# A change to a kernel

A Trainium2 kernel in raw Bass. Each change is traced through the code before it is run; then its result is given, and at the end why.

## The kernel

This version passes the check below. Parts that the changes do not touch are left out, as marked.

~~~python
import numpy as np
import concourse.bass as bass
import concourse.mybir as mybir
from concourse.alu_op_type import AluOpType as ALU
F32 = mybir.dt.float32
BF16 = mybir.dt.bfloat16
I32 = mybir.dt.int32
ACT = mybir.ActivationFunctionType
X = mybir.AxisListType.X
P = 128
B, L, D = 2, 1024, 128
T = B * L
NT = T // P
NTB = L // P
BLK = 512
NB = T // BLK
TPB = BLK // P
# ... lines 18 to 23 left out
class Arena:
    def __init__(self, nc, words):
        self.t, self.words, self.top = nc.alloc_sbuf_tensor("arena", [P, words], F32), words, 0
# ... lines 27 to 41 left out
class Count:
    def __init__(self, nc, name):
        self.sem, self.n = nc.alloc_semaphore(name), 0
    def on(self, instruction, by=1):
        instruction.then_inc(self.sem, by)
        self.n += by
        return self.n
class Core:
# ... lines 50 to 52 left out
        self.own_dve, self.own_act, self.own_pool = (Count(nc, "own_" + n) for n in ("dve", "act", "pool"))
# ... lines 54 to 72 left out
    def load(self, name, source, shape, dtype=F32):
        self.loads.on(self.sp.dma_start(self.sb(name, shape, dtype)[:], source), 16)
def dve_step(c, instruction):
    c.own_dve.on(instruction)
    c.dve.wait_ge(c.own_dve.sem, c.own_dve.n)
def norm_stats(c, x, n):
    dve, own, bn, mv = c.dve, c.own_dve, c.mem["bn"], c.mem["mv"]
    for t in range(n * TPB, (n + 1) * TPB):
        own.on(dve.bn_stats(bn[:, t, :], x[:, t, :]))
    dve.wait_ge(own.sem, own.n)
    for t in range(n * TPB, (n + 1) * TPB):
        own.on(dve.bn_aggr(mv[:, t, :], bn[:, t, :]))
def norm_roots(c, eps):
    dve, own, mv, rs = c.dve, c.own_dve, c.mem["mv"], c.mem["rs"]
# ... lines 87 to 96 left out
    pe, ps, k, xn, ident = c.pe, c.psum, c.turn, c.mem["xn"], c.mem["ident"]
# ... lines 98 to 104 left out
def norm_act(c, banks, out_at, blocks=range(NB)):
    act, ps, k, rs = c.act, c.psum, c.turn, c.mem["rs"]
# ... lines 107 to 109 left out
    for b in blocks:
        act.wait_ge(c.sem("n_turned"), NB * k + b + 1)
        act.copy(out_at(b), ps[:, banks[b % len(banks)], :]).then_inc(c.sem("n_xnt"), 1)
# ... lines 113 to 124 left out
    pe, ps, S = c.pe, c.psum, c.sem
# ... lines 126 to 132 left out
def route_pe(c, name, top):
    pe, ps, s, S = c.pe, c.psum, c.mem, c.sem
# ... lines 135 to 137 left out
    chosen = s["sel" if top == 2 else "first"][:].rearrange("p t e -> p (t e)")
    pe.matmul(ps[:, 3, 0:NT * NE], s["earlier"][:], chosen, start=True, stop=True)
    pe.matmul(ps[:, 4, 0:NT * NE], s["ones"][:], chosen, start=True, stop=True).then_inc(S(name + "_counted"), 1)
    step = 2 * TPB
    for q in range(0, TC, step):
        pe.wait_ge(S(name + "_lane"), q // step + 1)
        pe.wait_ge(S(name + "_carry"), q // step + 1)
        for k in range(q, q + step):
# ... lines 146 to 148 left out
def route_act(c, name):
    c.act.wait_ge(c.sem(name + "_gap"), 1)
    c.act.activation(c.mem["l2"][:], c.mem["l2"][:], ACT.Exp).then_inc(c.sem(name + "_gexp"), 1)
def route_dve(c, name, bias, top):
    s, dve, own, ps, S = c.mem, c.dve, c.own_dve, c.psum, c.sem
# ... lines 154 to 156 left out
    lo, eq, first, second, pick, l1, l2, best = (s[v] for v in ("lo", "eq", "first", "second", "pick", "l1", "l2", "best"))
# ... lines 158 to 160 left out
    if bias is not None:
# ... lines 162 to 172 left out
    masks = [first]
    if top == 1:
        largest(lo, l1, first).then_inc(S(name + "_chosen"), 1)
        dve.wait_ge(S(name + "_chosen"), 1)
    else:
        masks.append(second)
        dve_step(c, largest(lo[:], l1, first))
        dve_step(c, dve.scalar_tensor_tensor(pick[:], first[:], -3e38, lo[:], ALU.mult, ALU.add))
        dve_step(c, largest(pick[:], l2, second))
        dve.tensor_tensor(s["sel"][:], first[:], second[:], ALU.add).then_inc(S(name + "_chosen"), 1)
        dve.tensor_tensor(l2[:], l2[:], l1[:], ALU.subtract).then_inc(S(name + "_gap"), 1)
    dve.wait_ge(c.own_pool.sem, c.filled)
    before, total = ps[:, 3, 0:NT * NE], ps[:, 4, 0:NT * NE]
# ... lines 186 to 188 left out
    step = 1
    while step <= NT:
        dve_step(c, dve.tensor_tensor(b[:, NT:2 * NT + 1, :], a[:, NT:2 * NT + 1, :],
                                      a[:, NT - step:2 * NT + 1 - step, :], ALU.add))
        a, b, step = b, a, 2 * step
    count = a[:, 2 * NT, :].unsqueeze(2).broadcast_to([P, NE, NT])
    more, tiles, begin, end, below = (s[n] for n in ("more", "tiles", "begin", "end", "below"))
    dve_step(c, dve.tensor_tensor(more[:], count, s["mult"][:].unsqueeze(1).broadcast_to([P, NE, NT]), ALU.is_gt))
# ... lines 197 to 200 left out
    own.on(dve.tensor_tensor(end[:], begin[:], tiles[:], ALU.add))
    dve_step(c, dve.tensor_scalar(begin[:], begin[:], float(P), None, ALU.mult))
# ... lines 203 to 205 left out
    for k, mask in enumerate(masks):
        own.on(dve.tensor_tensor(pick2[:, k], row[:], mask[:], ALU.mult))
# ... lines 208 to 210 left out
    own.on(dve.tensor_scalar(whole[:, 1], whole[:, 0], 7, None, ALU.logical_shift_right))
    dve_step(c, dve.tensor_scalar(whole[:, 0], whole[:, 0], P - 1, None, ALU.bitwise_and))
    own.on(dve.tensor_copy(s["tile_b"][:], whole[:, 1]))
# ... lines 214 to 217 left out
    step = 2 * TPB
    groups = [slice(q, q + step) for q in range(0, TC, step)]
    for r in groups:
        dve.tensor_tensor(at_tile[:, r, :], flat(s["tile_b"])[:, r].unsqueeze(2).broadcast_to([P, step, n]),
                          s["tiles_b"][:].unsqueeze(1).broadcast_to([P, step, n]), ALU.is_equal).then_inc(S(name + "_tile"), 1)
    for r in groups:
        dve.tensor_tensor(at_lane[:, r, :], flat(s["lane_b"])[:, r].unsqueeze(2).broadcast_to([P, step, P]),
                          s["lanes_b"][:].unsqueeze(1).broadcast_to([P, step, P]), ALU.is_equal).then_inc(S(name + "_lane"), 1)
    after, owner, expert = s["after"], s["owner"], s["expert"]
# ... lines 227 to 230 left out
    dve.tensor_scalar(expert[:], owner[:], float(NE - 1), None, ALU.min).then_inc(S(name + "_owned"), 1)
# ... lines 232 to 235 left out
    own.on(dve.tensor_scalar(s["source"][:], tok[:], -1.0, 0.0, ALU.add, ALU.max))
# ... lines 237 to 240 left out
def route_pool(c, name, top):
    s, pool, S = c.mem, c.pool, c.sem
    n, step, values = width_of(top), 2 * TPB, s["values"]
    for q in range(0, top * NT, step):
        r = slice(q, q + step)
        pool.wait_ge(S(name + "_tile"), q // step + 1)
        pool.tensor_tensor(s["carry"][:, r], s["at_tile"][:, r, :].unsqueeze(2).broadcast_to([P, step, 2, n]),
                           values[:, :, r].rearrange("p c k -> p k c").unsqueeze(3).broadcast_to([P, step, 2, n]),
# ... lines 249 to 266 left out
    pe, ps, m, S = c.pe, c.psum, c.mem, c.sem
# ... lines 268 to 306 left out
def experts_dve(c, name, top, gated, x=None):
    dve, ps, m, S = c.dve, c.psum, c.mem, c.sem
# ... lines 309 to 316 left out
    for s in range(n + 3):
# ... lines 318 to 336 left out
        if not gated and s in BIAS_STEPS:
            at = slice(BIAS_STEPS[s] * TPB, (BIAS_STEPS[s] + 1) * TPB)
            for of, by in ((c.mem["xn"], m["f1_bo"]), (x, m["f1_beta"])):
                c.own_dve.on(dve.tensor_tensor(of[:, at, :], of[:, at, :], by[:].unsqueeze(1).broadcast_to([P, TPB, D]), ALU.add))
def experts_act(c, name, top, gated):
    act, ps, m, S = c.act, c.psum, c.mem, c.sem
# ... lines 343 to 345 left out
    for s in range(n + 2):
# ... lines 347 to 353 left out
        if g.there:
            act.wait_ge(hturned, g.t + 1)
            act.copy(ht[:], ps[:, 4, :]).then_inc(hcopied, 1)
def experts_pool(c, name, top, src, dst):
    pool, m, S = c.pool, c.mem, c.sem
# ... lines 359 to 408 left out
def sorted_memory(c, w, top, up):
# ... lines 410 to 412 left out
    for name, shape in (("lo", [P, NT, NE]), ("wide", [P, NT, 32]), ("eq", [P, NT, NE]), ("best", [P, NT]),
                        ("first", [P, NT, NE]), ("second", [P, NT, NE]), ("sel", [P, NT, NE]), ("pick", [P, NT, NE]),
# ... lines 415 to 432 left out
    c.own_pool.on(c.pool.memset(c.mem["ones"][:], 1.0))
    for name in ("scan0", "scan1"):
        c.own_pool.on(c.pool.memset(c.mem[name][:], 0.0))
# ... lines 436 to 452 left out
    dve, own, S = c.dve, c.own_dve, c.sem
# ... lines 454 to 473 left out
def ffn0_act(c):
# ... lines 475 to 479 left out
    for n in range(NB):
        for k in (1, 0):
            c.act.wait_ge(c.sem(f"f0_back{n}{k}"), 16)
            for t in range(n * TPB, (n + 1) * TPB):
                z = c.act.activation(back[:, k, t, :], back[:, k, t, :], ACT.Identity, scale=g[:, k, t:t + 1])
# ... lines 485 to 512 left out
def ffn1_dve(c, x):
    m, dve, own, S = c.mem, c.dve, c.own_dve, c.sem
# ... lines 515 to 524 left out
    def statistics(n):
        dve.wait_ge(S("f1_summed"), n + 1)
        for t in range(n * TPB, (n + 1) * TPB):
            own.on(dve.bn_stats(bn[:, t, :], y[:, t, :]))
        dve.wait_ge(own.sem, own.n)
        for t in range(n * TPB, (n + 1) * TPB):
            own.on(dve.bn_aggr(mv[:, t, :], bn[:, t, :]))
        dve.wait_ge(own.sem, own.n)
        at = slice(n * TPB, (n + 1) * TPB)
        dve.tensor_scalar(rs[:, at], mv[:, at, 1], 1e-12, None, ALU.add).then_inc(S("f1_var"), 1)
# ... lines 535 to 547 left out
    statistics(0)
    statistics(1)
    scales(0)
    statistics(2)
    scales(1)
    statistics(3)
# ... lines 554 to 557 left out
def ffn1_act(c):
    m, act, S = c.mem, c.act, c.sem
# ... lines 560 to 562 left out
    def scaled(n):
        act.wait_ge(S("f1_summed"), n + 1)
        act.wait_ge(S("f1_off"), n + 1)
        for t in range(n * TPB, (n + 1) * TPB):
            z = act.activation(back[:, t, :], y[:, t, :], ACT.Identity, scale=rs[:, t:t + 1], bias=off[:, t:t + 1])
# ... lines 568 to 577 left out
    pool, m, S = c.pool, c.mem, c.sem
# ... lines 579 to 602 left out
    ffn1_pool(c)
def ffn1_layout(a, out):
    out["f1_rw"] = np.pad(a["L1_ffn_Wr"].T, ((0, 0), (0, 32 - NE)))
    out["f1_up"] = a["L1_ffn_W1"].transpose(1, 0, 2)
    out["f1_bias"] = a["L1_ffn_b1"]
    out["f1_down"] = a["L1_ffn_Wo"].reshape(FC, P, D).transpose(1, 0, 2).reshape(P, 1, F)
    out["f1_bo"], out["f1_gamma"], out["f1_beta"] = a["L1_ffn_bo"], a["L1_ffn_gamma"], a["L1_ffn_beta"]
NH, HD = 16, 8
NG = 4
HG = NH // NG
PAIRS = 7
KR = PAIRS * HD
KA = KR + 3
S1B = 64
QH = L // BLK
U = 2 * NTB
G = B * NG
TILES = 2 * U * G
AHEAD = 26
UNITS1 = ((1, 0), (1, 1), (0, 0), (0, 1), (1, 2), (1, 3), (0, 2), (0, 3))
DVE_UNITS = (1, 2)
NORM_BANKS = (3, 4, 5, 6)
FIRST = 3
# ... lines 626 to 631 stand in the diff
    c.sb("a1_q", [P, NG, HG, L], BF16)
    c.sb("a1_p", [P, 3 * HG, BLK])
    c.sb("a1_o", [P, B * NG * QH, BLK])
    c.mem["a1_t"] = c.mem["a1_o"][:, 8:16, :].rearrange("p (n k) t -> p n k t", k=2)
    c.sb("a1_mx", [P, 2, HG * 4])
    c.sb("a1_mn", [P, 2, HG * 4])
    c.sb("a1_mt", [P, 3, 32], BF16)
    c.sb("a1_ob", [P, 2, BLK])
    c.sb("a1_rd", [P, 2, BLK // 32])
def attn1_ahead(c):
    pool, at = c.pool, AHEAD_AT
    for name, shape, dtype in (("a1_k", [P, NG, HG, L], BF16), ("a1_va", [P, NTB, NH, 32], F32), ("a1_ms", [P, 3, 32], BF16)):
        c.mem[name] = c.arena.cut(at, shape, dtype)
        at += words_of(shape, dtype)
    two = float(np.frombuffer(np.array([0x3F803F80], np.uint32).tobytes(), np.float32)[0])
    pool_step(c, pool.memset(c.mem["a1_k"][32:64].rearrange("p g h t -> p (g h t)").bitcast(F32), two))
    pool_step(c, pool.memset(c.mem["a1_va"][:], 0.0))
    pool_step(c, pool.memset(c.mem["a1_va"][:, :, :, HD:HD + 1], 1.0))
    pool_step(c, pool.memset(c.mem["a1_ms"][:], 0.0))
def attn1_loads(c, w):
    at = TABLES_AT - 3076
    c.ahead = Count(c.nc, "ahead")
    for name, shape, whole in (("wq", [D, D], False), ("wqs", [D, D], False), ("wk", [D, D], False), ("wks", [D, D], False),
# ... lines 655 to 659 left out
        c.ahead.on(c.sp.dma_start(c.mem["a1_" + name][:], source.partition_broadcast(P) if whole else source), 16)
# ... lines 661 to 663 left out
def tiles_before(u):
    return [n for n in (2 * u + AHEAD, 2 * u + AHEAD + 1) if n < TILES]
def attn1_pe(c):
    pe, ps, m, S = c.pe, c.psum, c.mem, c.sem
    xnT, q, kk, va, pt, o = m["xnT"], m["a1_q"], m["a1_k"], m["a1_va"], m["a1_p"], m["a1_o"]
# ... lines 669 to 688 left out
    def max_half(n, half):
        g, qh, h, qt = tile_at(n)
        k, bank = g % NG, 3 + 2 * (n % 2)
        if half == 0:
            if n == 0:
                pe.wait_ge(S("a1_b6"), 1)
                pe.wait_ge(S("a1_first"), 3 * 16)
            if n == 1:
                pe.wait_ge(S("a1_b5"), 1)
            if n == 16:
                pe.wait_ge(S("a1_second"), 16)
            if n >= 32 and n % 32 == 0:
                pe.wait_ge(S(f"a1_one{g}"), 2 * 16)
            if n >= 2:
                pe.wait_ge(S("a1_red"), n - 1)
        rows = slice(S1B, S1B + KR)
        mm = pe.matmul(ps[:, bank + half, :], q[rows, k, h, (qh * 4 + qt) * P:(qh * 4 + qt + 1) * P],
                       kk[rows, k, h, half * BLK:(half + 1) * BLK], start=True, stop=True)
        if half == 1:
            mm.then_inc(S("a1_s1"), 1)
    def scores(u, h):
        st, qh, kb = u // U, u % U // NTB, u % NTB
        k, n = st % NG, u * HG + h
        if n == 0:
            pe.wait_ge(S("a1_b4"), 1)
            pe.wait_ge(S("a1_b7"), 1)
        if h == 0 and u % U == 0:
# ... lines 716 to 724 stand in the diff
        if kb == 0:
            pe.wait_ge(S("a1_va"), st + 1)
            if u >= NTB:
                pe.wait_ge(S("a1_o"), u // NTB)
        pe.wait_ge(S("a1_exp"), u * HG + HG)
        for h in range(HG):
            mm = pe.matmul(ps[32 * h:32 * h + 32, 7, :], va[:, kb, (st % NG) * HG + h, :],
                           pt[:, (u % 3) * HG + h, :], start=kb == 0, stop=kb == NTB - 1, skip_group_check=True)
# ... lines 733 to 738 stand in the diff
        mm.then_inc(S("a1_out"), 1)
    project(0)
    project(1)
    project(2)
    norm_pe(c, NORM_BANKS, (2, 3))
    project_v(0)
    project_v(1)
    project(3)
    project_v(2)
    project_v(3)
    for n in LATER:
        project(n)
    for n in range(AHEAD):
        max_half(n, 0)
        max_half(n, 1)
    for u in range(G * U):
        beside = tiles_before(u)
        for i, n in enumerate(beside or (None, None)):
            scores(u, 2 * i)
            if n is not None:
                max_half(n, 0)
            scores(u, 2 * i + 1)
            if n is not None:
# ... lines 762 to 766 left out
    values(G * U - 2)
    project_out(2)
    values(G * U - 1)
    project_out(3)
def attn1_dve(c, x):
    dve, own, ps, m, S = c.dve, c.own_dve, c.psum, c.mem, c.sem
# ... lines 773 to 777 left out
    def project(n):
# ... lines 779 to 782 left out
        own.on(dve.scalar_tensor_tensor(t[:, 0, :], ps[:, bank1, :], m["a1_bcol"][:, b1:b1 + 1],
# ... lines 784 to 795 left out
    def max_tile(n):
# ... lines 797 to 801 left out
        dve.tensor_reduce(mx[:, qh, h * 4 + qt:h * 4 + qt + 1],
                          ps[:, bank:bank + 2, :].rearrange("p a b -> p (a b)"), X, ALU.max).then_inc(S("a1_red"), 1)
# ... lines 804 to 816 left out
    for n in range(TILES):
# ... lines 818 to 820 left out
    max_rows(2 * G - 1)
    o, rd, halves, rows = m["a1_o"], m["a1_rd"], G * QH, m["xn"][:].rearrange("p t d -> p (t d)")
    def turn(n):
# ... lines 824 to 829 left out
        else:
            dve.wait_ge(S("a1_pv"), G * U)
            dve_step(c, dve.transpose(m["a1_ob"][:, k, :], ps[:, 7, :]))
        dve_step(c, dve.reciprocal(rd[:, k, :], ob[:, :, HD]))
        own.on(dve.tensor_tensor(oc[:, :, g * HD:(g + 1) * HD], ob[:, :, 0:HD],
                                 rd[:, k, :].unsqueeze(2).broadcast_to([P, BLK // 32, HD]), ALU.mult))
# ... lines 836 to 857 left out
def attn1_act(c):
    act, ps, m, S = c.act, c.psum, c.mem, c.sem
    pt, o = m["a1_p"], m["a1_o"]
    norm_act(c, NORM_BANKS, xnt_block(c), (0, 1))
    act.wait_ge(c.ahead.sem, c.ahead.n)
    def leading(n):
# ... lines 864 to 868 left out
        act.copy(m["a1_part"][:, n % 4, 0, :], m["a1_t"][:, n % 4, 0, :]).then_inc(S("a1_h0"), 1)
    def following(n):
# ... lines 871 to 874 left out
        act.copy(m["a1_part"][:, n % 4, 1, :], m["a1_t"][:, n % 4, 1, :]).then_inc(S("a1_h1"), 1)
    def biased(n):
# ... lines 877 to 882 left out
        for k, bank in enumerate(BANKS[n]):
# ... lines 884 to 886 left out
    def project_v(b):
        act.wait_ge(S("a1_vp"), b + 1)
        act.copy(m["a1_v"][:, b * TPB:(b + 1) * TPB, :], ps[:, 3 + b, :].rearrange("p (t d) -> p t d", d=D)).then_inc(S("a1_v"), 1)
    leading(0)
    following(0)
    leading(1)
    norm_act(c, NORM_BANKS, xnt_block(c), (2, 3))
    leading(2)
    following(1)
    following(2)
    project_v(0)
    project_v(1)
    leading(3)
    project_v(2)
    project_v(3)
    biased(6)
    biased(5)
    following(3)
    biased(4)
    biased(7)
    for n in (4, 5):
        leading(n)
        following(n)
    leading(6)
    for u in range(G * U):
        for h in range(HG):
            n = u * HG + h
# ... lines 914 to 920 stand in the diff
            leading(7)
        if u == 5:
            following(7)
        if u > 1 and u % NTB == 1:
            act.wait_ge(S("a1_pv"), u - 1)
            act.copy(o[:, u // NTB - 1, :], ps[:, 7, :]).then_inc(S("a1_o"), 1)
    table_ahead(c)
def pool_step(c, instruction):
    c.own_pool.on(instruction)
    c.pool.wait_ge(c.own_pool.sem, c.own_pool.n)
def attn1_pool(c, x):
    pool, own, m, S = c.pool, c.own_pool, c.mem, c.sem
    va, v, mx, mn, msp = m["a1_va"], m["a1_v"], m["a1_mx"], m["a1_mn"], m["a1_ms"]
    pool.wait_ge(c.ahead.sem, c.ahead.n)
    def subtract(n):
        k = 0 if n == 0 else n - 2
        t, part = m["a1_t"][:, n % 4], m["a1_part"][:, n % 4]
        pool.wait_ge(S("a1_h0"), n + 1)
        pool.tensor_tensor(t[:, 1, :], t[:, 0, :], part[:, 0, :], ALU.subtract).then_inc(S("a1_r1"), 1)
        pool.wait_ge(S("a1_r1"), k + 1)
        pool.wait_ge(S("a1_h1"), n + 1)
        pool.tensor_tensor(part[:, 2, :], t[:, 1, :], part[:, 1, :], ALU.subtract).then_inc(S("a1_r2"), 1)
        pool.wait_ge(S("a1_r2"), k + 1)
# ... lines 944 to 952 left out
    def values(st):
        k, b = st % NG, st // NG
        if st >= NG:
            pool.wait_ge(S("a1_pv"), (st - NG + 1) * U)
        at = slice(k * HG * HD, (k + 1) * HG * HD)
        pool.tensor_tensor(va[:, :, k * HG:(k + 1) * HG, 0:HD],
                           v[:, b * NTB:(b + 1) * NTB, at].rearrange("p t (h d) -> p t h d", d=HD),
                           m["a1_bv"][:, at].rearrange("p (h d) -> p h d", d=HD).unsqueeze(1).broadcast_to([P, NTB, HG, HD]),
                           ALU.add).then_inc(S("a1_va"), 1)
        pool.wait_ge(S("a1_va"), st + 1)
    def split_rows(e):
        k = e % 2
        pool.wait_ge(S("a1_red"), 16 * (e + 1))
# ... lines 966 to 988 left out
    for e in range(3, 2 * G):
        split_rows(e)
        if e >= 6 and e % 2 == 0 and e // 2 + 1 < G:
            values(e // 2 + 1)
def attn1_sp(c):
    nc, sp, m, S = c.nc, c.sp, c.mem, c.sem
    q, kk, mt = m["a1_q"], m["a1_k"], m["a1_mt"]
    scr = [nc.dram_tensor(f"scr_{n}", [NH, HD, PAIRS, T], BF16, kind="Internal").ap() for n in "qk"]
    scr_m = nc.dram_tensor("scr_m", [2, 3, HG * 4, 4, 32], BF16, kind="Internal").ap()
    def store(n, third, heads, sem):
# ... lines 999 to 1001 left out
        elif n in DVE_UNITS:
# ... lines 1003 to 1005 left out
        at = slice(heads[0] * HD, heads[1] * HD)
# ... lines 1007 to 1013 left out
    def load(what, base, k, at, to, sem):
        sp.dma_start((q, kk)[what][base:base + KR, k, :, to],
                     scr[what][k * HG:(k + 1) * HG, :, :, at].rearrange("h d r t -> (d r) h t")).then_inc(S(sem), 16)
# ... lines 1017 to 1020 left out
    def max_rows(e):
# ... lines 1022 to 1026 left out
        sp.dma_start(q[KR:KA, g % NG, :, qh * BLK:(qh + 1) * BLK],
                     scr_m[qh].rearrange("a (h t) r j -> a h (t r j)", h=HG)).then_inc(S(f"a1_mrow{qh}"), 16)
    block = [slice(b * BLK, (b + 1) * BLK) for b in range(QH)]
    first, others = (0, HG), (HG, NH)
    for n in range(FIRST):
        for third in range(3):
            store(n, third, first, "a1_sf")
# ... lines 1034 to 1059 left out
    for e in range(3, 2 * G):
# ... lines 1061 to 1064 left out
        if e % 2 == 1 and e // 2 + 3 < G:
# ... lines 1066 to 1068 left out
            sp.wait_ge(S("a1_pv"), U * (g - NG + 1))
            group(0, g, f"a1_two{g}")
    for qh in range(2):
        sp.wait_ge(S(f"a1_mrow{qh}"), 16 * G)
# ... lines 1073 to 1079 left out
def attn1_layout(a, out):
# ... lines 1081 to 1085 left out
    out["a1_wo"] = a["L1_attn_Wo"].T.reshape(NG, HG, HD, D).transpose(1, 0, 2, 3).reshape(D, D)
# ... lines 1087 to 1090 left out
    inv = (f(1.0) / f(10000.0) ** (np.arange(0, HD, 2, dtype=f) / f(HD))).astype(f)
    ang = np.repeat(np.arange(L, dtype=f)[:, None] * inv[None, :], 2, axis=1).T
    sign = np.where(np.arange(HD) % 2 == 0, f(-1), f(1))[:, None]
# ... lines 1094 to 1097 left out
NCH = L // CH
S6 = 6
PAD = 32
GR = NCH // 4
QT, KTOK, AT, TT, VBTOK, KBTOK = range(6)
EYE, WT, QS = 0, 1, 2
W_, SUO = (0, 5), ((1, 2), (3, 4))
ORD = (0, 2, 1, 3)
# ... lines 1106 to 1115 left out
FIRS = ((1, 0, 1), (2, 1, 2), (3, 3, 8))
UNITS = ((), (5, 1), (2, 0))
# ... lines 1118 to 1121 left out
KN, KB = AT, TT
# ... lines 1123 to 1127 left out
def attn0_memory(c, w, x_in):
    sp, x, S = c.sp, c.mem["x"], c.sem
    def first(name, source, shape):
# ... lines 1131 to 1135 left out
    first("a0_w3", w["a0_w3"], [D, 3, D])
# ... lines 1137 to 1142 left out
    first("a0_bw", w["a0_bw"], [D, D])
    first("a0_tapc", w["a0_tapc"], [D, 2, 4])
# ... lines 1145 to 1176 left out
    m["br"] = brf.rearrange("p (s t) -> p s t", s=S6)
    m["raw"] = (m["br"][:, 4, :], m["br"][:, 0, :])
# ... lines 1179 to 1186 left out
    m["xp"] = m["xnT"][:, 0:B * (L + 3)].rearrange("p (b t) -> p b t", b=B)
    m["xnd"] = m["xn"][:].rearrange("p t d -> p (t d)")
    m["prod"] = m["xnd"][:, 0:4 * HALF * HALF].rearrange("p (u i j) -> p u i j", u=4, i=HALF)
    m["rr"] = m["part"][:, 2:4, :]
    m["sbuf"] = a.take([P, 2, B, 3, CH])
    m["st"] = a.take([P, B, CH])
    m["uh"] = a.take([P, B, CH])
    end = a.top
    a.top = begin
    m["stt"] = a.take([P, NB, BLK])
    m["sqb"] = a.take([P, 2, BLK])
    m["fu"] = a.take([P, T])
    m["hg"] = a.take([P, T])
    m["expand"] = a.take([P, S6, D])
    m["fw1row"] = a.take([P, D])
    m["spread"] = a.take([P, S6, D], BF16)
    m["spread0"] = a.take([P, 3, D], BF16)
    m["rest0"] = a.take([P, D])
    m["ident_b"] = a.take([P, P], BF16)
    m["parts"] = a.take([P, NT, 3, 24], BF16)
    m["rest"] = a.take([P, NT, 24])
    m["turned"] = a.take([P, NB, BLK], BF16)
    c.expand, c.fw1row = w["a0_expand"], w["a0_fw1row"]
# ... lines 1210 to 1216 stand in the diff
    sp, m, S = c.sp, c.mem, c.sem
    v4, br = m["v4"], m["br"]
    sp.wait_ge(S("a0_vpad"), 1)
    for b in range(B):
        sp.wait_ge(S("a0_conv_out"), 2 * b + 2)
        for j in range(4):
            for g in range(H0):
                sp.dma_start(v4[32 * j:32 * j + 32, g, b, PAD + j:PAD + L],
                             br[32 * g:32 * g + 32, 5, b * L:b * L + L - j]).then_inc(S(f"a0_v4{b}"), 16)
    sp.wait_ge(S("a0_part"), NB)
    sp.dma_start(m["expand"][0:72], c.expand).then_inc(S("a0_expand"), 16)
    sp.dma_start(m["fw1row"][0:72], c.fw1row.partition_broadcast(72)).then_inc(S("a0_expand"), 16)
def attn0_pool(c):
    pool, m, S = c.pool, c.mem, c.sem
    v4, br, tmp, stt, fu, w1s, ttf = (m[n] for n in ("v4", "br", "tmp", "stt", "fu", "a0_w1s", "ttf"))
    pool.memset(v4[:, :, :, 0:PAD + 4], 0.0).then_inc(S("a0_vpad"), 1)
    pool.wait_ge(S("a0_q"), NB)
    pool_step(c, pool.memset(ttf, 0.0))
    for b in range(B):
        one = pool.memset(ttf[:, 2 * b * MAT:2 * b * MAT + CH * CH:CH + 1], 1.0)
    one.then_inc(S("a0_eyed"), 1)
    pool.wait_ge(c.loads.sem, c.loads.n)
    pool.wait_ge(S("a0_conv_out"), NB)
    for n in range(NB):
        pool.wait_ge(S("a0_qk"), 4 * (n // 2) + n % 2 + 1)
        pool.tensor_scalar(br[:, 0, block_sl(n)], br[:, 5, block_sl(n)], m["a0_fw1"][:, 0:1], None, ALU.mult).then_inc(S("a0_f1"), 1)
    pool.tensor_scalar(w1s[0:64], w1s[0:64], 1.0 / DK, None, ALU.mult).then_inc(S("a0_w1sc"), 1)
    pool.wait_ge(S("a0_w1sc"), 1)
    pool.tensor_scalar(w1s[96:128], w1s[96:128], float(DK - 1) ** -0.5, None, ALU.mult).then_inc(S("a0_w1sc"), 1)
# ... lines 1246 to 1269 left out
    for j in (0, 1):
        t, to = tmp[:, j], fu[:, block_sl(ORD[j])]
# ... lines 1272 to 1286 left out
def attn0_dve(c, x):
    dve, own, ps, m, S = c.dve, c.own_dve, c.psum, c.mem, c.sem
    bt, tt, op, br, raw, am, xnd, asub = (m[n] for n in ("bt", "tt", "op", "br", "raw", "am", "xnd", "asub"))
# ... lines 1290 to 1343 left out
    dve_step(c, dve.tensor_tensor(xnd, br[:, 5, :], bt, ALU.mult))
    for b in range(B):
        dve.transpose(op[:, :, b, VBTOK, :], xnd[:, b * L:(b + 1) * L].rearrange("p (n i) -> p n i", i=CH)).then_inc(S("a0_tok"), 1)
    g0, g1, g2 = (m["a0_tt"][:, k, :] for k in range(3))
    dve.scalar_tensor_tensor(g0, m["a0_temp"][:], -1.0, m["a0_temp"][:], ALU.mult, ALU.min).then_inc(S("a0_g0"), 1)
    dve.tensor_copy(sbuf[:, :, :, EYE, :].rearrange("p k b i -> p (k b) i"),
                    m["a0_diag"][:].unsqueeze(1).broadcast_to([P, 2 * B, CH])).then_inc(S("a0_begun"), 1)
    def chunks(flat, n):
        return flat[:, block_sl(n)].rearrange("p (n i) -> p n i", i=CH)
    def operand(n, slot):
        k = BLK // CH
        return op[:, n % 2 * k:n % 2 * k + k, n // 2, slot, :]
    def normalized(u):
        n, key = 2 * (u // 4) + u % 2, u % 4 < 2
        dve.wait_ge(S("a0_share"), u + 1)
        dve.tensor_tensor(operand(n, KN if key else QT), chunks(raw[key], n),
                          ps[:, SHARE[u % 4], :].rearrange("p (n i) -> p n i", i=CH), ALU.mult).then_inc(S("a0_qk"), 1)
    def weighted(n, u):
        dve.wait_ge(S("a0_qk"), u + 1)
        dve.tensor_tensor(operand(n, KB), operand(n, KN), chunks(bt, n), ALU.mult).then_inc(S("a0_kb"), 1)
    for b in range(B):
        normalized(4 * b)
        normalized(4 * b + 1)
        weighted(2 * b, 4 * b)
        weighted(2 * b + 1, 4 * b + 1)
# ... lines 1369 to 1377 stand in the diff
        prods = ps[:, PRODS[n % 3], 0:8 * CH].rearrange("p (n o i) -> p n o i", o=2, i=CH)
        own.on(dve.tensor_tensor(am[:, b, :, 4 * g:4 * g + 4].rearrange("p i n -> p n i"), prods[:, :, 1, :],
# ... lines 1380 to 1385 stand in the diff
    for b in range(B):
        own.on(dve.transpose(op[:, :, b, KBTOK, :], op[:, :, b, KB, :]))
    dve.wait_ge(S("a0_asub"), B)
    dve.wait_ge(S("a0_eyed"), 1)
    dve.wait_ge(S("a0_tok"), 2)
    asub_d, tt_d, prod = m["asub_d"], m["tt_d"], m["prod"]
    for i in range(1, HALF):
        dve_step(c, dve.tensor_tensor(prod[:, :, 0:i, 0:i], asub_d[:, :, i, 0:i].unsqueeze(2).broadcast_to([P, 4, i, i]),
                                      tt_d[:, :, 0:i, 0:i], ALU.mult))
        dve_step(c, dve.tensor_reduce(tt_d[:, :, 0:i, i], prod[:, :, 0:i, 0:i], X, ALU.add))
    zt = m["zt"]
    places = (xnd[:, 0:T // 2], xnd[:, T // 2:T], raw[0][:, T // 4:3 * T // 4])
    def multiplied(k, shape, first, second):
        rows, columns, depth = shape
        terms = places[k % 3][:, 0:rows * columns * depth].rearrange("p (i j k) -> p i j k", i=rows, j=columns)
        own.on(dve.tensor_tensor(terms, first.broadcast_to([P, rows, columns, depth]), second.broadcast_to([P, rows, columns, depth]), ALU.mult))
        return terms
    def lower(k):
        b, at = k % 2, k // 2 * QUART
        return multiplied(k, (QUART, HALF, HALF - at), asub[b][:, HALF:CH, at:HALF].unsqueeze(1),
                          tt[b][:, at:at + QUART, at:HALF].unsqueeze(2))
    def upper(k):
        b, at = k % 2, k // 2 * QUART
        return multiplied(k, (HALF, QUART, at + QUART), zt[:, b, :, 0:at + QUART].unsqueeze(2),
                          turned[:, b, at:at + QUART, 0:at + QUART].unsqueeze(1))
    def product(terms_of, out_of):
        terms, made, sums = terms_of(0), own.n, []
        for k in range(8):
# ... lines 1414 to 1418 left out
            sums.append(own.on(dve.tensor_reduce(out_of(k % 2, slice(k // 2 * QUART, k // 2 * QUART + QUART)), terms, X, ALU.add)))
            terms, made = following, later
    turned = m["a0_turned"]
    for b in range(B):
        own.on(dve.tensor_copy(turned[:, b], tt[b][:, HALF:CH, HALF:CH].rearrange("p k i -> p i k")))
# ... lines 1424 to 1431 left out
    delta = br[:, 4, :].rearrange("p (b n i) -> p b n i", b=B, i=CH)
# ... lines 1433 to 1492 left out
    def scaled(j):
        at = block_sl(ORD[j])
# ... lines 1495 to 1503 left out
    for j in range(NB):
        sl, t = block_sl(ORD[j]), tmp[:, j]
        for u, s in enumerate(BRANCH):
# ... lines 1507 to 1515 left out
            dve.tensor_tensor(to, br[:, s, sl], ps[:, WB[k % 3], :], ALU.mult).then_inc(S("a0_mul"), 1)
# ... lines 1517 to 1519 left out
            if u == 2 and j == 3:
                dve.wait_ge(S("a0_sum"), 2)
                first = block_sl(ORD[2])
                dve.tensor_tensor(fu[:, first], fu[:, first], tmp[:, 2, 1, :], ALU.add).then_inc(S("a0_fu"), 1)
# ... lines 1524 to 1534 left out
def attn0_act(c):
    act, own, ps, m, S = c.act, c.own_act, c.psum, c.mem, c.sem
    xp, z2, csum, raw, bt, br, sq, ab, rs, rr = (m[n] for n in ("xp", "z2", "csum", "raw", "bt", "br", "sq", "ab", "rs", "rr"))
# ... lines 1538 to 1541 left out
    def turned_rows(n):
        act.wait_ge(S("n_turned"), n + 1)
        at = n % 2 * BLK
        act.copy(xp[:, n // 2, 3 + at:3 + at + BLK], ps[:, SSUM[n % 2], :]).then_inc(S("n_xnt"), 1)
# ... lines 1546 to 1549 left out
    turned_rows(1)
    root(3)
    def convolved(n):
        act.wait_ge(S("a0_conv"), 8 * n + 8)
        own.on(act.activation(raw[1][:, block_sl(n)], csum[:, n % 2, 0, :], ACT.Silu))
        act.activation(br[:, 5, block_sl(n)], csum[:, n % 2, 1, :], ACT.Silu).then_inc(S("a0_conv_out"), 1)
        if n:
            act.wait_ge(S("a0_ss"), n)
        act.wait_ge(own.sem, own.n)
        act.activation(sq[:, 0, :], raw[1][:, block_sl(n)], ACT.Square)
        act.activation(sq[:, 1, :], raw[0][:, block_sl(n)], ACT.Square).then_inc(S("a0_sq"), 1)
    def projected(n):
        for s, bank in enumerate(CONV[n % 2][1:]):
            act.wait_ge(S("a0_kv"), 2 * n + s + 1)
            act.copy(z2[:, s, n // 2, 3 + n % 2 * BLK:3 + n % 2 * BLK + BLK], ps[:, bank, :]).then_inc(S("a0_z2"), 1)
    projected(0)
    for n in range(NB):
        bq, bk, _ = CONV[n % 2]
        if n < 2:
            turned_rows(n + 2)
        act.wait_ge(S("a0_q"), n + 1)
        own.on(act.activation(raw[0][:, block_sl(n)], ps[:, bq, :], ACT.Silu))
        if n < NB - 1:
            projected(n + 1)
# ... lines 1574 to 1579 stand in the diff
    act.wait_ge(own.sem, own.n)
    for b in range(B):
        act.activation(rr[:, b, :], ps[:, SSUM[b], :], ACT.Exp, scale=-0.5).then_inc(S("a0_norms"), 1)
    g0 = m["a0_tt"][:, 0, :]
    def softplus():
        act.wait_ge(S("a0_g0"), 1)
        act.activation(g0, g0, ACT.Exp).then_inc(S("a0_softplus"), 1)
        act.wait_ge(S("a0_softplus"), 1)
        act.activation(g0, g0, ACT.Ln, bias=1.0).then_inc(S("a0_softplus"), 1)
    def moments(k, s, n):
        if k >= 2:
# ... lines 1591 to 1599 stand in the diff
    def all_sums(n):
        act.wait_ge(S("a0_stat"), 5 * n + 5)
# ... lines 1602 to 1612 stand in the diff
            act.wait_ge(S("a0_share"), 2 * NB)
            all_sums(n - 1)
        act.wait_ge(S("a0_fir"), 3 * n + 2)
        moments(k + 2, 2, n)
        act.wait_ge(S("a0_f1"), n + 1)
        moments(k + 3, 0, n)
        if n == 0:
            softplus()
        filtered(n, 2)
    third(5 * NB - 1, NB - 1)
    all_sums(NB - 1)
    sbuf, op = m["sbuf"], m["op"]
    def begin_chunk(n):
        if n >= 2:
            act.wait_ge(S("a0_u"), (n - 1) * B)
        act.copy(sbuf[:, n % 2, :, QS, :], op[:, n, :, QT, :])
        act.wait_ge(S("a0_w"), n + 1)
        act.mul(sbuf[:, n % 2, :, WT, :], ps[:, W_[n % 2], 0:B * CH].rearrange("p (b i) -> p b i", b=B), -1.0).then_inc(S("a0_wn"), 1)
    sqb, stt, hg, lo, fu = (m[n] for n in ("sqb", "stt", "hg", "a0_lo", "fu"))
    def piece(n, buffer, begin, end):
        at = br[:, 4, n * BLK + begin:n * BLK + end]
        act.activation(ab[:, buffer, begin:end], at, ACT.Abs)
        return act.activation(sq[:, buffer, begin:end], at, ACT.Square)
    def square_of_sum(n, buffer):
        return act.activation(sqb[96:128, buffer, :], stt[0:32, n, :], ACT.Square, scale=float(DK) ** -0.5)
    def weight_rows(j):
        act.wait_ge(S("a0_turned"), j + 1)
        act.copy(m["turned"][0:72, j, :], ps[0:72, TB[j], :]).then_inc(S("a0_rows"), 1)
    def warm(k, function):
        act.activation(m["a0_warm"][:, k:k + 1], m["a0_one"][:], function)
    def beside(n):
# ... lines 1644 to 1654 left out
        if n == 20:
            act.wait_ge(S("a0_stat"), 21)
            act.copy(stt[:, 0, :], ps[:, SUMS[0], :]).then_inc(S("a0_hc"), 1)
        if n == 21:
            act.wait_ge(S("a0_stat"), 22)
            act.copy(stt[:, 2, :], ps[:, SUMS[2], :]).then_inc(S("a0_hc"), 1)
# ... lines 1661 to 1681 left out
        if n == 30:
            act.wait_ge(S("a0_hid"), 1)
            act.activation(hg[:, block_sl(0)], ps[:, HID[0], :], ACT.Gelu, bias=m["a0_b1"][:, 0:1]).then_inc(S("a0_ge"), 1)
            act.wait_ge(S("a0_oc"), B * 28)
            piece(1, 0, 256, 384)
        if n == 31:
            act.wait_ge(S("a0_hid"), 2)
            act.activation(hg[:, block_sl(2)], ps[:, HID[2], :], ACT.Gelu, bias=m["a0_b1"][:, 0:1]).then_inc(S("a0_ge"), 1)
# ... lines 1690 to 1698 left out
    warm(2, ACT.Exp)
    act.wait_ge(S("a0_lm"), 1)
    act.activation(lo[:, 0:8, :], lo[:, 0:8, :], ACT.Exp).then_inc(S("a0_lexp"), 1)
# ... lines 1702 to 1712 left out
    for j in (2, 3):
        n = ORD[j]
        act.wait_ge(S("a0_hid"), j + 1)
        act.activation(hg[:, block_sl(n)], ps[:, HID[n], :], ACT.Gelu, bias=m["a0_b1"][:, 0:1]).then_inc(S("a0_ge"), 1)
    warm(5, ACT.Exp)
    act.wait_ge(S("a0_lm"), 2)
    act.activation(lo[:, 8:16, :], lo[:, 8:16, :], ACT.Exp).then_inc(S("a0_lexp"), 1)
# ... lines 1720 to 1722 left out
    def squared(j):
# ... lines 1724 to 1728 left out
        act.activation(sq[:, j % 2, :], fu[:, block_sl(ORD[j])], ACT.Square).then_inc(S("a0_fu2"), 1)
    def logged(j):
        act.wait_ge(S("a0_ms"), j + 1)
        own.on(act.activation(ps[:, MS[j], :], ps[:, MS[j], :], ACT.Ln, bias=m["a0_eps"][:, 1:2], scale=1.0 / DK))
    def rooted(j):
        act.activation(ps[:, MS[j], :], ps[:, MS[j], :], ACT.Exp, scale=-0.5).then_inc(S("a0_rr"), 1)
# ... lines 1735 to 1752 left out
def attn0_pe(c):
    pe, ps, m, S = c.pe, c.psum, c.mem, c.sem
    xp, br, sq, ab, v4, op = (m[n] for n in ("xp", "br", "sq", "ab", "v4", "op"))
# ... lines 1756 to 1763 left out
    def square_sums(n):
        pe.wait_ge(S("a0_sq"), n + 1)
        if n == 0:
            pe.wait_ge(S("n_xnt"), NB)
        for s in range(2):
            at = 64 * s + 32 * (n % 2)
            mm = pe.matmul(ps[at:at + 32, SSUM[n // 2], :], m["a0_sel"][:, 0, :], sq[:, s, :], start=True, stop=True, skip_group_check=True)
        mm.then_inc(S("a0_ss"), 1)
    def projected(n):
        pe.wait_ge(S("n_xnt"), n + 1)
        if n == 0:
            pe.wait_ge(S("a0_l_a0_w3"), 16)
        if n >= 2:
            pe.wait_ge(S("a0_bt"), n - 1)
        for s, bank in enumerate(CONV[n % 2][1:]):
            pe.matmul(ps[:, bank, :], m["a0_w3"][:, s + 1, :], xp[:, n // 2, 3 + n % 2 * BLK:3 + n % 2 * BLK + BLK],
                      start=True, stop=True).then_inc(S("a0_kv"), 1)
    turned_rows(0)
    projected(0)
    turned_rows(1)
    pe.wait_ge(S("a0_wf"), 1)
    for n in range(NB):
        b, t0, (bq, bk, _) = n // 2, n % 2 * BLK, CONV[n % 2]
        for j in range(4):
            mm = pe.matmul(ps[:, bq, :], m["a0_wf"][:, j, :], xp[:, b, t0 + j:t0 + j + BLK], start=j == 0, stop=j == 3)
        mm.then_inc(S("a0_q"), 1)
        if n < 2:
            turned_rows(n + 2)
        if n < NB - 1:
            projected(n + 1)
        if n == 0:
            pe.wait_ge(S("a0_l_a0_bw"), 16)
        pe.wait_ge(S("a0_z2"), 2 * n + 1)
        pe.matmul(ps[:, bk, :], m["a0_bw"][:], xp[:, b, 3 + t0:3 + t0 + BLK], start=True, stop=True).then_inc(S("a0_b"), 1)
        if n == 1:
# ... lines 1799 to 1805 stand in the diff
        if u == 0:
            pe.wait_ge(S("a0_bt"), NB)
        if u == 3:
            pe.wait_ge(S("a0_fir"), 2)
        if u >= 4:
            pe.wait_ge(S("a0_qk"), u - 3)
        pe.matmul(ps[:, SHARE[u % 4], :], m["a0_share"][at:at + 32, :], rr[at:at + 32, b, :],
                  start=True, stop=True).then_inc(S("a0_share"), 1)
    def products(n):
        b, g = n // GR, n % GR
        if n == 0:
            pe.wait_ge(S("a0_qk"), 2 * NB)
            pe.wait_ge(S("a0_kb"), NB)
        if n >= 3:
            pe.wait_ge(S("a0_am"), n - 2)
        prods = ps[:, PRODS[n % 3], 0:8 * CH].rearrange("p (n o i) -> p n o i", o=2, i=CH)
        for cc in range(4):
            for hs in HEADS:
                mm = pe.matmul(prods[hs, cc], op[hs, 4 * g + cc, b, KN, :], op[hs, 4 * g + cc, b, QT:KB + 1:KB - QT, :],
# ... lines 1825 to 1835 stand in the diff
        for q, moving in enumerate((br[:, s, block_sl(n)], ab[:, k % 2, :], sq[:, k % 2, :], sq[:, k % 2, :])):
            mm = pe.matmul(ps[32 * q:32 * q + 32, SUMS[n] if s == 4 else STAT[n % 2], :], m["a0_sel"][:, s, :], moving,
                           start=start, stop=stop, skip_group_check=True)
        mm.then_inc(S("a0_stat"), 1)
    pe.wait_ge(S("a0_wfir"), 1)
    pe.wait_ge(S("a0_z2"), 2 * NB)
    pe.wait_ge(S("a0_bt"), NB)
    step = 0
    for n in range(NB):
        b, t0, k = n // 2, n % 2 * BLK, 5 * n
        if n in (0, 2):
# ... lines 1847 to 1853 stand in the diff
                for h in range(H0):
                    mm = pe.matmul(ps[32 * h:32 * h + 32, fir_bank(n, i), :], m["a0_wfir"][:, (g0 + g) * H0 + h, :],
                                   v4[:, h, b, PAD + t0 - 4 * g:PAD + t0 - 4 * g + BLK],
                                   start=g == 0, stop=g == ng - 1, skip_group_check=True)
                if g == ng - 1:
                    mm.then_inc(S("a0_firm"), 1)
                between(step)
                step += 1
            if i == 1 and n:
                statistics(k - 1, 3, n - 1, False, True)
            if i == 1 and n == 1:
# ... lines 1865 to 1875 stand in the diff
    def make_w(n, b):
        for hs in HEADS:
            mm = pe.matmul(ps[hs, W_[n % 2], b * CH:(b + 1) * CH], op[hs, n, b, KBTOK, :], op[hs, n, b, TT, :],
                           start=True, stop=True, skip_group_check=True)
        if b == B - 1:
            mm.then_inc(S("a0_w"), 1)
    def make_u(n, b):
        for hs in HEADS:
            pe.matmul(ps[hs, SUO[n % 2][b], BU], op[hs, n, b, VBTOK, :], op[hs, n, b, TT, :],
                      start=True, stop=False, skip_group_check=True)
    def keep_busy(columns):
        pe.matmul(ps[:, 6, 0:columns], zeros[:, 0:P], zeros[:, 0:1].broadcast_to([P, columns]), start=True, stop=True)
    stt, hg, lo, fu = m["stt"], m["hg"], m["a0_lo"], m["fu"]
    def inner(n, begin, end):
        at = xp[:, n // 2, 3 + n % 2 * BLK + begin:3 + n % 2 * BLK + end]
        pe.matmul(ps[:, HID[n], begin:end], m["a0_w1x"][:], at, start=begin == 0, stop=False, skip_group_check=True)
    def inner_stats(n, begin, end):
        return pe.matmul(ps[:, HID[n], begin:end], m["a0_w1s"][:], stt[:, n, begin:end], start=False, stop=True, skip_group_check=True)
    def beside(n):
        if n < 18:
            keep_busy(256)
        if n == 18:
            statistics(20, 4, 0, True, True)
        if n == 19:
            statistics(21, 4, 2, True, True)
# ... lines 1901 to 1929 left out
    for n in range(NCH):
# ... lines 1931 to 1941 left out
        for b in range(B):
            pe.wait_ge(S("a0_uh"), n * B + b + 1)
            so = ps[:, bank[b], 0:3 * CH].rearrange("p (o i) -> p o i", o=3)[:, 0:3:2, :]
            for hs in HEADS:
                mm = pe.matmul(so[hs], uh[hs, b, :], op[hs, n, b, KTOK:AT + 1, :],
# ... lines 1947 to 1953 left out
    def gate_logits(j, e):
# ... lines 1955 to 1959 left out
        if e is not None:
# ... lines 1961 to 1997 left out
    statistics(22, 4, 1, True, True)
    statistics(23, 4, 3, True, True)
# ... lines 2000 to 2038 left out
def attn0_layout(a, out):
# ... lines 2040 to 2049 left out
    for q, k in enumerate((0, 2, 3, 1)):
# ... lines 2051 to 2105 left out
def common_memory(c, w):
# ... lines 2107 to 2109 left out
    c.arena = Arena(c.nc, WORDS)
    c.arena.words = TABLES_AT
    c.rows_x = [c.nc.dram_tensor(f"rows_x{k}", (T, D), F32).ap() for k in range(2)]
    c.rows_y = [c.nc.dram_tensor(f"rows_y{k}", (top * T + width_of(top) * P, D), F32).ap() for k, top in enumerate((2, 1))]
# ... lines 2114 to 2124 left out
    c.arena.words = AHEAD_AT
# ... lines 2126 to 2154 left out
~~~

## The check

Each version is built for the chip and then run in the instruction-level simulator with its race detector on. The run must end, and the outputs must be finite and agree with the reference within bounds. A version can fail by a data race, a semaphore race, a deadlock, NaN or inf, wrong values, a read of memory that it has not written, or a refusal by the build. The simulator fills memory that was never written with NaN and refuses most reads of bytes that still belong to an earlier tile. The race detector takes semaphore waits and drains, with what follows from them, as order. Queue order serves between TensorE's matmuls and transposes, except in the row-tile case below; on another engine it does not order a compute instruction's write after an earlier compute instruction's read, whatever the distance. It also counts as data races, when nothing orders them, two engines on one PSUM bank and 32-partition quadrant, reads included; two matmuls from different row tiles of one tiling mode into one bank and quadrant; and two Pool instructions in which different Q7 cores both read or both write the same 16 partitions, the cores being counted from each operand's start partition. A wait on an engine's compute instruction covers its earlier compute instructions. Most reads of SBUF or PSUM bytes last written under another tensor's name are refused, padding included.

## Change 1, to the kernel above

~~~diff
--- before.py
+++ after.py
@@ -626,6 +626,12 @@
 LATER = (4, 6, 5, 7)
 BANKS = ((0, 1), (2, 7), (0, 1), (2, 7), (0, 1), (5, 6), (3, 4), (2, 7))
 OUT_UNITS = {G * U - 7: 0, G * U - 5: 1}
+LAST_MAXIMA = (TILES - AHEAD + 1) // 2 + 1
+def score_bank(n):
+    first = LAST_MAXIMA * HG
+    return n % 3 if n < first else ((5, 6) + tuple((first + k) % 3 for k in range(3)))[(n - first) % 5]
+def score_ahead(n):
+    return max((k for k in range(max(0, n - 5), n) if score_bank(k) == score_bank(n)), default=None)
 def attn1_memory(c, w):
     c.sb("a1_part", [P, 4, 3, BLK], BF16)
     c.sb("a1_v", [P, NT, D])
@@ -716,9 +722,11 @@
             pe.wait_ge(S(f"a1_two{st}"), 2 * 16)
         if h == 0 and kb == 0:
             pe.wait_ge(S(f"a1_mrow{qh}"), 16 * (st + 1))
-        if n >= 3:
-            pe.wait_ge(S("a1_exp"), n - 2)
-        pe.matmul(ps[:, n % 3, :], kk[0:KA, k, h, kb * P:(kb + 1) * P],
+        if score_ahead(n) is not None:
+            pe.wait_ge(S("a1_exp"), score_ahead(n) + 1)
+        elif n >= LAST_MAXIMA * HG:
+            pe.wait_ge(S("a1_red"), TILES)
+        pe.matmul(ps[:, score_bank(n), :], kk[0:KA, k, h, kb * P:(kb + 1) * P],
                   q[0:KA, k, h, qh * BLK:(qh + 1) * BLK], start=True, stop=True).then_inc(S("a1_s2"), 1)
     def values(u):
         st, qh, kb = u // U, u % U // NTB, u % NTB
@@ -733,6 +741,7 @@
         mm.then_inc(S("a1_pv"), 1)
     def project_out(b):
         pe.wait_ge(S("a1_back"), b + 1)
+        pe.wait_ge(S("a1_exp"), max((n + 1 for n in range(LAST_MAXIMA * HG, G * U * HG) if score_bank(n) == 3 + b), default=1))
         for j in range(TPB):
             mm = pe.matmul(ps[:, 3 + b, j * D:(j + 1) * D], xnT[:, (b * TPB + j) * P:(b * TPB + j + 1) * P],
                            m["a1_wo"][:], start=True, stop=True)
@@ -914,7 +923,7 @@
             act.wait_ge(S("a1_s2"), n + 1)
             if h == 0 and u >= 3:
                 act.wait_ge(S("a1_pv"), u - 2)
-            act.activation(pt[:, (u % 3) * HG + h, :], ps[:, n % 3, :], ACT.Exp, scale=float(HD) ** -0.5).then_inc(S("a1_exp"), 1)
+            act.activation(pt[:, (u % 3) * HG + h, :], ps[:, score_bank(n), :], ACT.Exp, scale=float(HD) ** -0.5).then_inc(S("a1_exp"), 1)
         if u == 0:
             following(6)
         if u == 4:
@@ -1210,7 +1219,7 @@
     assert a.top - begin <= H0 * B * (PAD + L) + 2 * T
     a.top = end
 def fir_bank(n, i):
-    return (5, 0)[i] if n == 0 and i < 2 else 5 + (3 * n + i) % 3
+    return (5, 0, 5)[i] if n == 0 else 5 + (3 * n + i + 1) % 3
 def block_sl(n):
     return slice(n * BLK, (n + 1) * BLK)
 def attn0_sp(c):
@@ -1369,9 +1378,6 @@
         normalized(4 * b + 2)
         normalized(4 * b + 3)
     dve.wait_ge(S("a0_kb"), NB)
-    for b in range(B):
-        own.on(dve.transpose(op[:, :, b, KTOK, :], op[:, :, b, KN, :]))
-    dve.wait_ge(own.sem, own.n)
     for n in range(B * GR):
         b, g = n // GR, n % GR
         dve.wait_ge(S("a0_ap"), n + 1)
@@ -1380,6 +1386,8 @@
                                  m["a0_strict"][:].unsqueeze(1).broadcast_to([P, 4, CH]), ALU.mult))
         dve.tensor_tensor(op[:, 4 * g:4 * g + 4, b, AT, :], prods[:, :, 0, :],
                           m["a0_incl"][:].unsqueeze(1).broadcast_to([P, 4, CH]), ALU.mult).then_inc(S("a0_am"), 1)
+        if n in (3, 7):
+            own.on(dve.transpose(op[:, :, n // 4, KTOK, :], op[:, :, n // 4, KN, :]))
     dve.wait_ge(own.sem, own.n)
     for b in range(B):
         dve.transpose(asub[b], am[:, b]).then_inc(S("a0_asub"), 1)
@@ -1574,6 +1582,10 @@
         act.wait_ge(S("a0_b"), n + 1)
         act.activation(bt[:, block_sl(n)], ps[:, bk, :], ACT.Tanh, scale=0.5).then_inc(S("a0_bt"), 1)
         convolved(n)
+    def filtered(n, i):
+        act.wait_ge(S("a0_firm"), n * 3 + i + 1)
+        act.copy(br[:, FIRS[i][0], block_sl(n)], ps[:, fir_bank(n, i), :]).then_inc(S("a0_fir"), 1)
+    filtered(0, 0)
     for b in range(B):
         act.wait_ge(S("a0_ss"), 2 * b + 2)
         own.on(act.activation(ps[:, SSUM[b], :], ps[:, SSUM[b], :], ACT.Ln, bias=m["a0_eps"][:, 0:1]))
@@ -1591,9 +1603,6 @@
             act.wait_ge(S("a0_stat"), k - 1)
         act.activation(ab[:, k % 2, :], br[:, s, block_sl(n)], ACT.Abs)
         act.activation(sq[:, k % 2, :], br[:, s, block_sl(n)], ACT.Square).then_inc(S("a0_mom"), 1)
-    def filtered(n, i):
-        act.wait_ge(S("a0_firm"), n * 3 + i + 1)
-        act.copy(br[:, FIRS[i][0], block_sl(n)], ps[:, fir_bank(n, i), :]).then_inc(S("a0_fir"), 1)
     def third(k, n):
         act.wait_ge(S("a0_fir"), 3 * n + 3)
         moments(k, 3, n)
@@ -1602,11 +1611,14 @@
         act.copy(m["part"][:, n, :], ps[:, STAT[n % 2], :]).then_inc(S("a0_part"), 1)
     for n in range(NB):
         k = 5 * n
-        filtered(n, 0)
         if n:
+            filtered(n, 0)
             third(k - 1, n - 1)
-        moments(k, 5, n)
-        filtered(n, 1)
+            moments(k, 5, n)
+            filtered(n, 1)
+        else:
+            filtered(n, 1)
+            moments(k, 5, n)
         act.wait_ge(S("a0_fir"), 3 * n + 1)
         moments(k + 1, 1, n)
         if n:
@@ -1799,7 +1811,6 @@
             pe.wait_ge(c.loads.sem, c.loads.n)
         if n:
             square_sums(n - 1)
-    square_sums(NB - 1)
     def shared(u):
         b, at = u // 4, 32 * (u % 4)
         pe.wait_ge(S("a0_norms"), b + 1)
@@ -1825,11 +1836,17 @@
                                start=True, stop=True, skip_group_check=True)
         mm.then_inc(S("a0_ap"), 1)
     def between(step):
-        if step == 2:
+        if step == 1:
+            square_sums(NB - 1)
+        if step == 5:
             for u in range(6):
                 shared(u)
-        if step == 3:
-            for n in range(B * GR):
+            statistics(0, 5, 0, True, False)
+            statistics(1, 1, 0, False, False)
+            shared(6)
+            shared(7)
+        if 8 <= step < 12:
+            for n in range(4 * step - 32, 4 * step - 28):
                 products(n)
     def statistics(k, s, n, start, stop):
         pe.wait_ge(S("a0_mom"), k + 1)
@@ -1847,7 +1864,7 @@
             pe.wait_ge(S(f"a0_v4{b}"), 256)
         for i, (_, g0, ng) in enumerate(FIRS):
             if n == 0 and i == 2:
-                pe.wait_ge(S("a0_norms"), B)
+                pe.wait_ge(S("a0_fir"), 1)
             if 3 * n + i >= 3:
                 pe.wait_ge(S("a0_fir"), 3 * n + i - 2)
             for g in range(ng):
@@ -1865,11 +1882,8 @@
                 pe.wait_ge(S("a0_qk"), 2 * NB)
             if i == 1 and n >= 2:
                 pe.wait_ge(S("a0_part"), n - 1)
-            for j, s in enumerate(UNITS[i]):
+            for j, s in enumerate(UNITS[i] if n or i == 2 else ()):
                 statistics(k + 2 * (i - 1) + j, s, n, s == 5, False)
-                if n == 0 and s == 5:
-                    shared(6)
-                    shared(7)
     statistics(5 * NB - 1, 3, NB - 1, False, True)
     sbuf, st, uh = m["sbuf"], m["st"], m["uh"]
     zeros = m["a0_zero"][:].bitcast(BF16)
~~~

### Trace

1. Hunks in order.
- New `LAST_MAXIMA`, `score_bank`, `score_ahead`: PSUM bank choice for attention-1 scores.
- `scores`: waits on `a1_exp` / `a1_red`, and the bank written.
- `project_out`: extra wait on `a1_exp` before banks 3 to 6.
- `attn1_act`: Exp reads `score_bank(n)`.
- `fir_bank`: n=0 gives 5, 0, 5; later n uses a rotated 5..7.
- `attn0_dve`: the `KTOK` transposes move from before the `a0_ap` loop to inside it at n=3 and n=7, and their `own` wait goes.
- `attn0_act`: `filtered` is defined earlier; `filtered(0, 0)` runs before the norms; the n=0 order changes.
- `attn0_pe`: `square_sums(NB - 1)` moves to step 1, shares and statistics 0, 1 to step 5, products to steps 8 to 11; the norms wait at i=2 becomes an `a0_fir` wait.

2. Score banks. G=8, U=16, HG=4, so TILES = 2*16*8 = 256 and LAST_MAXIMA = 231//2+1 = 116, first = 464. From there the cycle is (5, 6, 2, 0, 1), since 464%3 = 2.
- n=3: `score_ahead` = 0, wait 1, the old value.
- n=464 and 465: no predecessor, so `pe.wait_ge(S("a1_red"), TILES)`.
- n=466 on bank 2: k=461, wait 462. n=467 on bank 0: k=462. n=468 on bank 1: k=463.
- n=469 on bank 5: k=464, wait 465. Every reuse follows its Exp.

3. Can bank 5 or 6 still hold a maxima tile at n=464? The last tile 255 is issued at u=114 (2*114+27), and the reductions that read 3..6 are counted by `a1_red`; the wait for 256 closes it. The reductions need nothing from u=116 among the printed lines, so no cycle appears there.

4. `project_out(2)` takes bank 5: the last score there is n=509, wait 510. `project_out(3)` takes bank 6: n=510, wait 511. For b=0 and 1 the default is 1. All scores are issued before the final two calls, and Exp at u=127 needs `a1_pv` 125 only, which is already issued or due earlier. This hunk holds.

5. `fir_bank`. The sequence is 5, 0, 5, then 6, 7, 5 for each n≥1. Sequence 2 reuses bank 5 behind `pe.wait_ge(S("a0_fir"), 1)`. Sequence 5 reuses bank 5 behind `a0_fir` ≥ 3; sequence 6 reuses bank 6 behind ≥ 4. For n=1 on banks 6 and 7 the norms wait has been met inside `shared` at step 5. The tables `SSUM`, `SHARE`, `PRODS` and `STAT` are left out, so bank overlap cannot be settled directly.

6. Does moving `square_sums(3)` deadlock? ACT finishes `convolved(3)`, then `filtered(0, 0)` waits `a0_firm` 1, given at PE step 0. PE at step 1 waits `a0_sq` 4, already issued by ACT, and raises `a0_ss` to 4, on which the norms wait. At step 5 `shared(3)` needs `a0_fir` 2: ACT's `filtered(0, 1)` needs `a0_firm` 2, from step 2. Statistics 0 and 1 need `a0_mom` 1 and 2; `moments(0)` and `moments(1)` do not wait for `a0_stat`. `moments(2)` waits for `a0_stat` 1, given at step 5. The printed waits have no cycle, the producer of `a0_wfir` being unseen.

7. Products: with ng 1, 2, 8 the steps are 0, 1-2, 3-10 for n=0 and 11 for n=1, i=0. Steps 8..11 give ranges 0-3, 4-7, 8-11, 12-15, sixteen in all, matching B*GR with GR=8 (NCH=32, as `beside(31)` also suggests).

8. The moved transposes. The question is whether `KN` still holds the normalized keys at n=3. The slots are `QT, KTOK, AT, TT, VBTOK, KBTOK = range(6)` and then `KN, KB = AT, TT`. So `KN` is slot 2, the same bytes as `AT`. The loop writes `op[:, 4 * g:4 * g + 4, b, AT, :]` on each trip:
- n=0: b=0, chunks 0-3 of slot 2 overwritten by the masked product.
- n=1, 2, 3: chunks 4-7, 8-11, 12-15.
- After n=3: `dve.transpose(op[:, :, 0, KTOK, :], op[:, :, 0, KN, :])` reads all 32 chunks of slot 2 for b=0. Chunks 0-15 no longer hold keys.

At n=7 the transpose takes b=1, whose slot 2 is untouched until n=8, so those values are sound. For b=0 half of `KTOK` is wrong, and `KTOK` later feeds the state matmul `op[hs, n, b, KTOK:AT + 1, :]`.

9. Ordering of the same read. The `AT` write at n=3 raises `a0_am`, and the transpose follows at once on the same engine with no wait between. Could an earlier wait cover the preceding writes? `dve.wait_ge(S("a0_ap"), 4)` implies `products(3)` passed `a0_am` ≥ 1, so only the n=0 write is ordered. The writes at n=1, 2 and 3 are not. The Trainium skill's VectorE page states that the drain does not make a same-engine read-after-write safe without a semaphore. Chunks 4-15 of slot 2 are therefore read with nothing ordering the read after the write.

10. The other side: the n=4 trip writes `AT` chunks 16-19 of b=0, which the transpose reads. The DVE waits `a0_ap` 5, which carries `a0_am` ≥ 2; the transpose counts on `own_dve` and is later than that increment. Nothing waits for it before the write, and outside TensorE queue order does not order a compute instruction's write after an earlier compute instruction's read. The `own` wait after the loop is too late. At n=8 the same arises for b=1: `a0_ap` 9 implies `a0_am` ≥ 6, before the n=7 transpose, so writing `AT` chunks 0-3 of b=1 is unordered too. The removed `dve.wait_ge(own.sem, own.n)` before the loop had supplied this order.

11. Weighing: the attention-1 hunks close by `a1_red` and `a1_exp`. The PE and ACT reordering shows no cycle, though its bank tables are unseen. The DVE move breaks both ordering and values on every schedule: slot 2 is read unordered against its own loop's writes, and half of b=0's keys are lost. The detector meets the unordered accesses during the run, before any output comparison, so the forecast is a data race in SBUF at the n=3 transpose, with wrong values behind it.

Verdict before the run: it fails with a data race (chance of passing: 4 in 100).

### Result

The version failed with a data race.

~~~text
RaceCondition: Single-core race (core 0)
READ(arena) without proper synchronization with prior op WRITE(arena) which is DVE instruction #119, but this READ is only synchronized with DVE instructions through #117.
Prior Instruction I-395 : DVE TensorTensor out=[dt.float32@arena_set+18851:[[46192, 128], [384, 4], [1, 32]]] in=[dt.float32@psum_set+1536:[[4096, 128], [64, 4], [1, 32]], dt.float32@arena_set+1972:[[46192, 128], [0, 4], [1, 32]]] op=AluOpType.mult  update:S[a0_am]++1
Current Instruction I-402 : DVE StreamTranspose out=[dt.float32@arena_set+17283:[[46192, 128], [384, 32], [1, 32]]] in=[dt.float32@arena_set+17315:[[46192, 128], [384, 32], [1, 32]]]  update:S[own_dve]++1
~~~

## Trying a fix

Step 9 found this: I-402 is the b=0 transpose at n=3, and #119 (I-395, 18851 = 17315 + 4 * 384) is the n=1 `AT` write; #117 is n=0's. Steps 8 and 10 add lost keys and later overwrites. Each batch must be transposed and awaited before its first `AT` write.

~~~diff
--- before.py
+++ after.py
@@ -1381,4 +1381,6 @@
     for n in range(B * GR):
         b, g = n // GR, n % GR
+        if n % GR == 0:
+            dve_step(c, dve.transpose(op[:, :, b, KTOK, :], op[:, :, b, KN, :]))
         dve.wait_ge(S("a0_ap"), n + 1)
         prods = ps[:, PRODS[n % 3], 0:8 * CH].rearrange("p (n o i) -> p n o i", o=2, i=CH)
@@ -1387,6 +1389,4 @@
         dve.tensor_tensor(op[:, 4 * g:4 * g + 4, b, AT, :], prods[:, :, 0, :],
                           m["a0_incl"][:].unsqueeze(1).broadcast_to([P, 4, CH]), ALU.mult).then_inc(S("a0_am"), 1)
-        if n in (3, 7):
-            own.on(dve.transpose(op[:, :, n // 4, KTOK, :], op[:, :, n // 4, KN, :]))
     dve.wait_ge(own.sem, own.n)
     for b in range(B):
~~~

The transposes now run at n=0 and n=8, each before its batch's slot 2 is overwritten. The wait on `a0_kb` orders the first read after the keys, and the wait in `dve_step` orders the later `AT` writes after each read. No count changes, and neither transpose needs a product, so no cycle arises. The remaining risk is a bank clash in the PE and ACT reordering, whose `PRODS`, `SHARE`, `SSUM` and `STAT` tables are left out. Chance of passing: 82 in 100.

The patched version passed the check.

The run confirms that transposing `KN` at n=0 and n=8, each time awaited, ends the fault; it was not run on a chip. The patch cures it and gives up the place behind trips 3 and 7: b=0's transpose is again awaited before the first trip, while b=1's stays inside the loop. The clash over left-out bank tables that the forecast feared did not show; the hunks kept passed together, none tested alone.

## Why change 1 failed

A VectorE read of bytes that an earlier VectorE instruction wrote must be ordered after that write by a wait, which may follow from other waits, or by an explicit drain; the Trainium skill's VectorE page says that the pipeline flush after each instruction does not make such a read safe. Before the change both transposes and their `own` wait stood ahead of the loop, so the aliasing of `KN` and `AT` did no harm.

A chip would be harmed (not run): even in strict program order the transpose finds masked products in chunks 0 to 15 of b=0 instead of keys.

The trace in hindsight. The forecast was right. Step 9 decided it, and it holds. Recounted: 116, first score 464, banks 5, 6, 2, 0, 1, sixteen products over steps 8 to 11, and `a0_am` 2 and 6 in step 10 all agree with the code.

The further faults, lost b=0 keys in step 8 and `AT` writes after an unfinished read in step 10, are absent from the patched version; no run shows them separately. Steps 5 and 6 left bank tables and the `a0_wfir` producer open. The patched version keeps `fir_bank`, the reordering and the score banks of steps 2 to 4, and it passes with them together.

To carry over. When a read is moved into a loop, resolve slot aliases such as `KN, KB = AT, TT` to numbers first, then check that the loop has not yet overwritten the bytes that the read needs. Check also that waits or an explicit drain order the read after every earlier write of those bytes, and the loop's later writes of them after the read, on the same VectorE queue too.
